# A change to a kernel

A Trainium2 kernel in Tile. Each change is traced through the code before it is run; then its result is given, and at the end why.

## The inputs

From the reference program:

~~~python
kernel_name = 'mk_conv_preact_d4_conv_nchw192_7a8d68'
~~~

The reference program's inputs, by name, type and shape:

~~~text
x: float32 [16, 192, 32, 32]
L0_conv_ln_w: float32 [192]
L0_conv_ln_b: float32 [192]
L0_conv_w_up: float32 [192, 768]
L0_conv_b_up: float32 [768]
L0_conv_conv_k: float32 [384, 4]
L0_conv_conv_b: float32 [384]
L0_conv_w_q: float32 [384, 384]
L0_conv_w_k: float32 [384, 384]
L0_conv_w_i: float32 [1152, 12]
L0_conv_b_i: float32 [12]
L0_conv_w_f: float32 [1152, 12]
L0_conv_b_f: float32 [12]
L0_conv_skip: float32 [384]
L0_conv_mh_w: float32 [384]
L0_conv_mh_b: float32 [384]
L0_conv_w_down: float32 [384, 192]
L0_conv_b_down: float32 [192]
L0_conv_w_lin: float32 [192, 192]
L0_conv_b_lin: float32 [192]
L0_conv_conv2_w: float32 [192, 192, 3, 3]
L0_conv_conv2_b: float32 [192]
L0_conv_bn_g: float32 [192]
L0_conv_bn_b: float32 [192]
L1_conv_preproj_w: float32 [6, 32]
L1_conv_preproj_b: float32 [6]
L1_conv_enc_w: float32 [2, 6, 3]
L1_conv_q_w: float32 [2, 6, 3]
L1_conv_k_w: float32 [2, 6, 3]
L1_conv_q_proj_w: float32 [4, 6]
L1_conv_q_proj_b: float32 [4]
L1_conv_k_proj_w: float32 [4, 6]
L1_conv_k_proj_b: float32 [4]
L1_conv_ln_gamma: float32 [4]
L1_conv_ln_beta: float32 [4]
L1_conv_raw_tau: float32 []
L1_conv_attn_gate: float32 []
L2_conv_w_off: float32 [18, 192, 3, 3]
L2_conv_b_off: float32 [18]
L2_conv_w_def: float32 [192, 1, 3, 3]
L3_conv_w_in: float32 [510, 192, 1, 1]
L3_conv_w_dw: float32 [1020, 1, 3, 3]
L3_conv_fft_w: float32 [510, 1, 1, 2, 2]
L3_conv_w_out: float32 [192, 510, 1, 1]
~~~

## The kernel

This version passes the check below. Parts that the changes do not touch are left out, as marked.

~~~python
import math
from contextlib import ExitStack
from types import SimpleNamespace
import numpy as np
import concourse.bass as bass
import concourse.tile as tile
from concourse import mybir
F32 = mybir.dt.float32
I32 = mybir.dt.int32
AF = mybir.ActivationFunctionType
ALU = mybir.AluOpType
AX = mybir.AxisListType
PSUM = bass.MemoryType.PSUM
ACT = {mybir.EngineType.Activation}
DRAM = bass.MemoryType.DRAM
HW = 1024
HS = 512
def groupstats(nc, pool, mm, cn, x):
    st = pool.tile([96, 2, 2, 6], F32, tag="gnst", name="gnst")
    mv = pool.tile([96, 2, 2], F32, tag="gnmv", name="gnmv")
    for k in range(2):
        for h in range(2):
            nc.vector.bn_stats(st[:, k, h, :], x[k][:, h * HS:(h + 1) * HS])
        nc.vector.bn_aggr(mv[:, k, :], st[:, k, :, :].rearrange("p a b -> p (a b)"))
    yield 1.5
    pg = mm("pgn")
    nc.tensor.matmul(pg[:96, 0:2], cn.g6, mv[:, :, 0], start=True, stop=True)
    yield 1.0
    gm = pool.tile([96, 2], F32, tag="gngm", name="gngm")
    nc.vector.tensor_copy(gm, pg[:96, 0:2])
    dd = pool.tile([96, 2], F32, tag="gndd", name="gndd")
# ... lines 32 to 35 left out
    pv = mm("pgv")
    nc.tensor.matmul(pv[:96, 0:2], cn.g6, dd, start=True, stop=True)
    yield 1.5
    rs = pool.tile([96, 2], F32, tag="gnrs", name="gnrs")
# ... lines 40 to 42 left out
def groupnorm(nc, pool, mm, cn, x, out):
    gm, rs = yield from groupstats(nc, pool, mm, cn, x)
    nm = pool.tile([96, 2], F32, tag="gnnm", name="gnnm")
    nc.vector.scalar_tensor_tensor(nm, gm, -1.0, rs, ALU.mult, ALU.mult)
    yield 1.5
    for k in range(2):
        xk = x[k] if len(out[k].shape) == 2 else x[k].rearrange("p (r w) -> p r w", w=32)
        nc.scalar.activation(out[k], xk, AF.Identity, bias=nm[:, k:k + 1], scale=rs[:, k:k + 1])
V96 = {"bn_g": 0, "bn_b": 1}
V192 = {"ln_w": 0, "ln_b": 1, "b_lin": 2, "b_down": 3, "conv2_b": 4}
V128 = {"b_up": 0, "conv_k": 6, "conv_b": 18, "skip": 21, "mh_w": 24, "mh_b": 27}
def const_cols(nc, pool, cn, vals):
    t = pool.tile([128, len(vals)], F32, name="constcols")
    for j, (name, v) in enumerate(vals):
        nc.vector.memset(t[:, j:j + 1], v)
        setattr(cn, name, t[:, j:j + 1])
def load(nc, pool, ap, name, eng=None):
    t = pool.tile(list(ap.shape), F32, name=name)
    (eng or nc.sync).dma_start(t, ap)
    return t
def weave(streams):
    streams = [[s[2] if len(s) > 2 else 0.0, s[1], s[0]] for s in streams]
    while streams:
        s = min(streams, key=lambda s: s[0])
        try:
            s[0] += next(s[2]) / s[1]
        except StopIteration:
            streams.remove(s)
def phase_a(tc, d, ydram, stats, cn, nb):
    nc = tc.nc
    with ExitStack() as ctx:
        wp = ctx.enter_context(tc.tile_pool(name="a_w", bufs=1))
        pp = ctx.enter_context(tc.tile_pool(name="a_ps", bufs=3, space=PSUM))
        slots = {"pconv": ("cv", 1), "pdown": ("dz", 1), "pz": ("dz", 1)}
        slots.update({n: ("ch", 2) for n in ("pvt", "pkt", "pinter", "pdc", "pintra", "ph")})
        def mm(name):
            tag, bufs = slots.get(name, ("mm", 2))
            return pp.tile([128, 512], F32, tag=tag, name=name, bufs=bufs)
        se = pp.tile([128, 2, 2, 256], F32, tag="se", name="se", bufs=1)
        dp = ctx.enter_context(tc.tile_pool(name="a_d", bufs=1, space=DRAM))
        gd = dp.tile([2 * nb, 4, 12, 128], F32, name="gd")
        qp = ctx.enter_context(tc.tile_pool(name="a_q", bufs=1))
        sctx = ctx.enter_context(ExitStack())
        sp = sctx.enter_context(tc.tile_pool(name="a_s", bufs=1))
# ... lines 87 to 89 left out
        wq = wp.tile([128, 3, 384], F32, name="wq")
        nc.sync.dma_start(wq, d["w_q"].rearrange("(k p) n -> p k n", p=128))
        wk = wp.tile([128, 3, 384], F32, name="wk")
        nc.sync.dma_start(wk, d["w_k"].rearrange("(k p) n -> p k n", p=128))
        wqk = sp.tile([128, 6, 44], F32, name="wqk")
        nc.sync.dma_start(wqk, d["w_if"][0:768].rearrange("(k p) n -> p k n", p=128))
        wif = wp.tile([128, 3, 44], F32, name="wif")
        nc.sync.dma_start(wif, d["w_if"][768:1152].rearrange("(k p) n -> p k n", p=128))
        bif = load(nc, wp, d["b_if"], "bif")
        wdown = wp.tile([128, 3, 256], F32, name="wdown")
        nc.sync.dma_start(wdown, d["w_down"].rearrange("(k p) n -> p k n", p=128))
        wlin = load(nc, wp, d["w_lin"], "wlin")
        wc2 = wp.tile([128, 5, 4, 192], F32, name="wc2")
# ... lines 103 to 108 left out
        ones1 = wp.tile([12, 128], F32, name="ones1")
        nc.vector.memset(ones1, 1.0)
        ones2 = wp.tile([128, 2, 128], F32, name="ones2")
        nc.vector.memset(ones2[:, 0, :], 1.0 / 192.0)
        nc.vector.memset(ones2[:, 1, :], 1.0 / 384.0)
        def c192(n):
            return v192[:, :, V192[n]]
        def c128(n, j):
            o = V128[n] + j
            return v128[:, o:o + 1]
        bup = wp.tile([128, 6], F32, name="bup")
# ... lines 120 to 125 left out
        wup2 = wp.tile([128, 2, 768], F32, name="wup2")
        for k in range(2):
            nc.vector.tensor_scalar_mul(wup2[:, k, :], wup[:, k, :], c192("ln_w")[:, k:k + 1])
        wqT = sp.tile([128, 3, 384], F32, name="wqT")
        nc.sync.dma_start(wqT, d["w_qT"].rearrange("(k p) n -> p k n", p=128))
        wkT = sp.tile([128, 3, 384], F32, name="wkT")
        nc.sync.dma_start(wkT, d["w_kT"].rearrange("(k p) n -> p k n", p=128))
        wg = wp.tile([128, 3, 44], F32, name="wg")
        for m in range(3):
            pb = mm("pwg")
            for k in range(6):
                src = wqT if k < 3 else wkT
                nc.tensor.matmul(pb[:, 0:44], src[:, k % 3, m * 128:(m + 1) * 128], wqk[:, k, :],
                                 start=(k == 0), stop=(k == 5))
            nc.vector.tensor_copy(wg[:, m, :], pb[:, 0:44])
        states = circuits(nc, d, cn, sp, qp)
        sctx.close()
        w0, w1, w2, w3 = (wc2[:, :, j, :] for j in range(4))
# ... lines 144 to 148 left out
        p1 = ctx.enter_context(tc.tile_pool(name="a_1", bufs=1))
        p2 = ctx.enter_context(tc.tile_pool(name="a_2", bufs=2))
        def t512(name):
            return p2.tile([128, HS], F32, tag="t512", name=name, bufs=4)
        v33_ = []
        for i in range(2):
            t = p1.tile([128, 12, 33], F32, name=f"v33{i}")
            nc.vector.memset(t[:, :, 32:33], 1.0)
            v33_.append(t)
        w12 = p1.tile([76, 512], F32, name="w12")
        nc.vector.memset(w12, 0.0)
        qbd = p1.tile([128, 3, 2, 128], F32, name="qbd")
        nc.gpsimd.memset(qbd, 0.0)
        yraw_ = [p1.tile([128, 2, 16, 34], F32, name=f"yraw{i}") for i in range(2)]
        for t in yraw_:
            nc.gpsimd.memset(t, 0.0)
        yt = p1.tile([128, 4, 2, 34, 16], F32, name="yt")
        nc.gpsimd.memset(yt, 0.0)
        bn0 = p1.tile([128, nb, 2, 6], F32, name="bn0")
        bn1 = p1.tile([128, nb, 6], F32, name="bn1")
        cst = p1.tile([128, 3, 132], F32, name="cst")
        SC = 32.0 ** -0.5
        tables = "natural_log_exp_and_others"
        nc.scalar.preload_act_table_set(tables)
        def silu(*aps):
            with tc.manual_schedule(engines=ACT):
                nc.scalar.preload_act_table_set("silu_and_others")
                for ap in aps:
                    nc.scalar.activation(ap, ap, AF.Silu)
                nc.scalar.preload_act_table_set(tables)
        xs = [None] * nb
        prev = SimpleNamespace(xin=None, mc=None)
        def norm192(x):
            st = p2.tile([128, 2, 2, 6], F32, tag="gnst", name="gnst")
            mv = p2.tile([128, 2, 2], F32, tag="gnmv", name="gnmv")
# ... lines 184 to 187 left out
            def groups(name, v):
                p = mm(name)
                for k in range(2):
                    for j, r in ((0, 128), (1, 64)):
                        nc.tensor.matmul(p[:, k:k + 1], g192[:r, j, k, :], v[:r, j:j + 1],
                                         start=(j == 0), stop=(j == 1))
                return p[:, 0:2]
            gm = p2.tile([128, 2], F32, tag="gngm", name="gngm")
            nc.vector.tensor_copy(gm, groups("pgn", mv[:, :, 0]))
            dd = p2.tile([128, 2], F32, tag="gndd", name="gndd")
# ... lines 198 to 200 left out
            rs = p2.tile([128, 2], F32, tag="gnrs", name="gnrs")
# ... lines 202 to 206 left out
        def both(name, w, c0, x):
            p = [mm(name) for _ in range(2)]
            for i in range(2):
                nc.tensor.matmul(p[i], w[:, 0, c0 + i * 128:c0 + (i + 1) * 128], x[:, 0, :], start=True, stop=False)
            for i in range(2):
                r = slice(i * 64, i * 64 + 64)
                nc.tensor.matmul(p[i], w[r, 1, c0 + i * 128:c0 + (i + 1) * 128], x[r, 1, :], start=False, stop=True)
            return p
        def one(name, w, c0, x):
            p = mm(name)
            for k, r in ((0, 128), (1, 64)):
                nc.tensor.matmul(p, w[:r, k, c0:c0 + 128], x[:r, k, :], start=(k == 0), stop=(k == 1))
            return p
        def front(n, o):
            b, hf = n // 2, n % 2
            if hf == 0:
                x = p1.tile([128, 2, HW], F32, tag="x", name="x")
# ... lines 224 to 234 left out
            hn = p2.tile([128, 2, HS], F32, tag="hn", name="hn")
# ... lines 236 to 243 left out
            nc.scalar.activation(rs, rs, AF.Exp, scale=-0.5)
            nc.vector.tensor_mul(hn, hn, rs.unsqueeze(1).to_broadcast([128, 2, HS]))
            yield 9.0
            xin = p2.tile([128, 3, 3 + HS], F32, tag="xin", name="xin")
# ... lines 248 to 252 left out
            xa = p2.tile([128, 3, HS], F32, tag="xa", name="xa")
# ... lines 254 to 265 left out
            lin = p2.tile([128, 2, HS], F32, tag="lin", name="lin")
# ... lines 267 to 275 left out
            gt = p1.tile([44, HS], F32, tag="gt", name="gt")
# ... lines 277 to 279 left out
            gi = p1.tile([12, HS], F32, tag="gi", name="gi")
            nc.vector.tensor_copy(gi, gt[32:44, :])
            gf = gt[0:12, :]
            lf = p1.tile([12, HS], F32, tag="lf", name="lf")
# ... lines 284 to 287 left out
            m_ = p1.tile([12, 1 + HS], F32, tag="m", name="m")
# ... lines 289 to 293 left out
            mc = p2.tile([12, 1], F32, tag="mc", name="mc")
# ... lines 295 to 306 left out
            wt = p1.tile([12, 4, 128], F32, tag="lf", name="wt")
# ... lines 308 to 311 left out
            mch = p1.tile([12, 4], F32, tag="mch", name="mch")
            nc.vector.tensor_copy(mch, w1t[:, :, 0])
            nc.vector.tensor_tensor(w1t, gch, mch.unsqueeze(2).to_broadcast([12, 4, 128]), ALU.add)
            fc = p1.tile([12, 4], F32, tag="fc", name="fc")
# ... lines 316 to 318 left out
            qT = p2.tile([128, 3, HS], F32, tag="qT", name="qT")
            kT = p2.tile([128, 3, HS], F32, tag="kT", name="kT")
            for ct in range(3):
# ... lines 322 to 333 left out
                if ct == 1:
# ... lines 335 to 337 left out
                    wtm = p2.tile([128, 4, 76], F32, tag="wtm", name="wtm")
# ... lines 339 to 343 left out
                    fcb = p2.tile([128, 3, 4], F32, tag="fcb", name="fcb")
# ... lines 345 to 350 left out
        def quotients(c, num, ho):
            cs = slice(c * 128, (c + 1) * 128)
            den = p2.tile([128, 12], F32, tag="den", name="den")
# ... lines 354 to 356 left out
            mu = p2.tile([128, 12], F32, tag="mu", name="mu")
            nc.vector.tensor_reduce(mu, num[:, :, 0:32], AX.X, ALU.add)
            nc.vector.tensor_scalar_mul(mu, mu, 1.0 / 32.0)
            hc = p2.tile([128, 12, 32], F32, tag="hc", name="hc")
# ... lines 361 to 365 left out
            vr = p2.tile([128, 12], F32, tag="vr", name="vr")
# ... lines 367 to 404 left out
        def chunks(n, o):
# ... lines 406 to 409 left out
            for c in range(4):
                cs = slice(c * 128, (c + 1) * 128)
                v33 = v33_[c % 2]
                dm = p2.tile([128, 12, 128], F32, tag="dm", name="dm")
# ... lines 414 to 424 left out
                kw = p1.tile([128, 12, 32], F32, tag="kw", name="kw")
# ... lines 426 to 434 left out
                num = p2.tile([128, 12, 33], F32, tag="num", name="num")
# ... lines 436 to 440 left out
                if not (hf == 1 and c == 3):
# ... lines 442 to 447 left out
                    dc = p1.tile([128, 3, 132], F32, tag="dc", name="dc")
# ... lines 449 to 454 left out
                for ct in range(3):
# ... lines 456 to 462 left out
                    pt = p2.tile([128, 512], F32, tag="pt", name="pt")
# ... lines 464 to 475 left out
                if c == 1:
                    sz = p1.tile([128, 3, HS], F32, tag="sz", name="sz")
# ... lines 478 to 530 left out
        def fronts():
            for n in range(2 * nb):
                yield from front(n, os_[n])
        def recurrences():
            for n in range(2 * nb):
                yield from chunks(n, os_[n])
            yield 3.0
            yield from late.todo
        def convolutions():
            for b in range(nb):
                yield from conv(b)
# ... lines 542 to 546 left out
RV = {"preproj_b": (0, 6), "gamma": (6, 4), "beta": (10, 4), "raw_tau": (14, 1), "gate": (15, 1), "ang": (16, 108)}
def angle_sin(nc, pool, out, v, n, name):
    vi = pool.tile([64, n], I32, name=name + "_i")
    vf = pool.tile([64, n], F32, name=name + "_f")
    nc.vector.tensor_copy(vi, v)
    nc.vector.tensor_copy(vf, vi)
    r = pool.tile([64, n], F32, name=name + "_r")
# ... lines 554 to 561 left out
def circuits(nc, d, cn, p1, p2):
    coef = p2.tile([64, 6, 36], F32, name="q_coef")
    gp, gq, gr, gu, nq, nr = (coef[:, i, :] for i in range(6))
    def gates():
        ang = p1.tile([64, 108], F32, name="ang")
        o, n = RV["ang"]
        nc.sync.dma_start(ang, d["rowvec"][0:1, o:o + n].partition_broadcast(64).rearrange("q o n -> q (o n)"))
        s = p1.tile([64, 108], F32, name="q_s")
        c = p1.tile([64, 108], F32, name="q_c")
        v = p1.tile([64, 108], F32, name="q_v")
        nc.vector.tensor_scalar_mul(v, ang, 0.25 / math.pi)
        angle_sin(nc, p1, s, v, 108, "qs")
        v2 = p1.tile([64, 108], F32, name="q_v2")
# ... lines 575 to 580 left out
        def prod(a, b_, name):
            t = p1.tile([64, 36], F32, name=name)
            nc.vector.tensor_mul(t, a, b_)
            return t
# ... lines 585 to 602 left out
    def fresh(tag="q_st"):
        return p2.tile([64, 3, 64], F32, tag=tag, name="qst", bufs=2)
    def gate(st, i, g):
        hi, lo = 1 << i, 32 >> i
        sc_ = slice(g, g + 1)
        def half(x, b_, comp):
            w = x.rearrange("p c (h b l) -> p (c h) b l", h=hi, b=2)
            return w[:, comp * hi:(comp + 2) * hi, b_, :]
        new = fresh()
        tmp = p2.tile([64, 2, 64], F32, tag="q_tmp", name="qtmp", bufs=1)
# ... lines 613 to 625 left out
    def cnot(st, i, j):
        new = fresh()
        if j == i + 1:
            def part(x, c_, t_):
                return x.rearrange("p k (h c t l) -> p (k h) c t l", h=1 << i, c=2, t=2)[:, :, c_, t_, :]
            def keep(x):
                return x.rearrange("p k (h c m) -> p (k h) c m", h=1 << i, c=2)[:, :, 0, :]
        else:
            def part(x, c_, t_):
                return x.rearrange("p k (t m c) -> p k t m c", t=2, c=2)[:, :, t_, :, c_]
            def keep(x):
                return x.rearrange("p k (m c) -> p (k m) c", c=2)[:, :, 0]
        nc.vector.tensor_copy(keep(new), keep(st))
        nc.vector.tensor_copy(part(new, 1, 0), part(st, 1, 1))
        nc.vector.tensor_copy(part(new, 1, 1), part(st, 1, 0))
        return new
    def pqc(st, which):
        for dpt in range(2):
            for i in range(6):
                st = gate(st, i, which * 12 + dpt * 6 + i)
                yield 1.0
            for i in range(6):
                st = cnot(st, i, (i + 1) % 6)
                if i % 2:
                    yield 0.5
        return st
    def states():
        st = fresh()
        nc.vector.memset(st, 0.0)
        nc.vector.tensor_copy(st[:, 1, :], cn.ident[0:64, 0:64])
        enc = yield from pqc(st, 0)
        ekeep = p2.tile([64, 3, 64], F32, name="q_enc")
        nc.vector.tensor_copy(ekeep, enc)
        for w in range(2):
            st = yield from pqc(ekeep, 1 + w)
            for r in range(2):
                nc.vector.tensor_copy(cn.lqk[r * 64:r * 64 + 64, w, :], st[:, 1:3, :].rearrange("p c l -> p (c l)"))
            yield 1.0
    gates()
    return states()
def phase_b(tc, d, out, ydram, stats, cn, nb):
    nc = tc.nc
    with ExitStack() as ctx:
        wp = ctx.enter_context(tc.tile_pool(name="b_w", bufs=1))
        p1 = ctx.enter_context(tc.tile_pool(name="b_1", bufs=1))
        p2 = ctx.enter_context(tc.tile_pool(name="b_2", bufs=2))
        dp = ctx.enter_context(tc.tile_pool(name="b_d", bufs=1, space=DRAM))
        pp = ctx.enter_context(tc.tile_pool(name="b_ps", bufs=2, space=PSUM))
        def big(name):
            return pp.tile([128, 1024], F32, tag="big", name=name, bufs=2)
        def mm(name):
            return pp.tile([128, 512], F32, tag="mm", name=name, bufs=2)
        def ps(tag):
            return pp.tile([128, 512], F32, tag=tag, name=tag, bufs=1)
        def sb(tag, bufs, n=HW):
            return lambda name: p2.tile([128, n], F32, tag=tag, name=name, bufs=bufs)
        v4, e4, u4 = sb("v4", 5), sb("e4", 3), sb("u4", 3)
        u8 = sb("u8", 2, 2048)
        psit, xp, u384 = sb("psit", 2, HS), sb("xp", 3, HS), sb("u384", 2, 384)
        def pairs(name):
            return p2.tile([128, 2, 192], F32, tag="acc", name=name, bufs=5)
        def xtile(name):
            return p2.tile([96, 2, HW], F32, tag="x", name=name, bufs=2)
        v96 = load(nc, wp, d["v96"], "v96b")
        preproj = load(nc, wp, d["preproj"], "preproj")
        rv = wp.tile([128, 16], F32, name="rv")
        nc.sync.dma_start(rv, d["rowvec"][0:1, 0:16].partition_broadcast(128).rearrange("q o n -> q (o n)"))
        def row(n):
            o, m = RV[n]
            return rv[:, o:o + m]
        zsgn = load(nc, wp, d["zsgn"], "zsgn")
        projT = load(nc, wp, d["projT"], "projT")
        woff = wp.tile([96, 2, 9, 32], F32, name="woff")
        nc.sync.dma_start(woff, d["w_off"].rearrange("(k p) t n -> p k t n", p=96))
        wdef = wp.tile([128, 9, 192], F32, name="wdef")
        nc.sync.dma_start(wdef.rearrange("p t c -> p (t c)"),
                          d["w_def"].partition_broadcast(128).rearrange("q o n -> q (o n)"))
        gridb = wp.tile([128, 8, 18], F32, name="gridb")
        nc.sync.dma_start(gridb.rearrange("p t c -> p (t c)"), d["grid"])
        boff = wp.tile([128, 18], F32, name="boff")
        nc.sync.dma_start(boff, d["b_off"].partition_broadcast(128).rearrange("q n o -> q (n o)"))
        nc.vector.tensor_tensor(gridb, gridb, boff.unsqueeze(1).to_broadcast([128, 8, 18]), ALU.add)
        wdw = wp.tile([128, 24, 4], F32, name="wdw")
        nc.sync.dma_start(wdw[:, :, 0:3], d["w_dw"].rearrange("p (n x) -> p n x", x=3))
# ... lines 710 to 714 left out
        wout = wp.tile([128, 2, 2, 192], F32, name="wout")
        nc.sync.dma_start(wout, d["w_out"])
        win = wp.tile([96, 2, 512], F32, name="win")
        nc.sync.dma_start(win, d["w_in"].rearrange("(k p) a n -> p k (a n)", p=96))
        fft = wp.tile([128, 4, 2, 2], F32, name="fft")
# ... lines 720 to 722 left out
        for w in range(2):
            nc.tensor.matmul(pa[:, w * 4:w * 4 + 4], zsgn, projT[:, w, :], start=True, stop=True)
        amat = wp.tile([128, 2, 52], F32, name="amat")
        nc.vector.memset(amat, 0.0)
        nc.vector.tensor_copy(amat[:, :, 20:24], pa[:, 0:8].rearrange("p (a b) -> p a b", a=2))
        projb = load(nc, wp, d["projb"], "projb")
        tw = wp.tile([128, 8], F32, name="tauw")
# ... lines 730 to 742 left out
        rtau = wp.tile([128, 2], F32, name="rtau")
        nc.vector.reciprocal(rtau[:, 0:1], tw[:, 3:4])
        nc.vector.tensor_scalar_mul(rtau[:, 1:2], rtau[:, 0:1], -1.0)
        nc.vector.tensor_scalar_mul(rtau[:, 0:1], rtau[:, 0:1], 2.0)
        bnst = v4("bnst")[:96, 0:2 * nb * 12].rearrange("p (k b h s) -> p k b h s", k=2, b=nb, h=2)
        nc.sync.dma_start(bnst, stats.rearrange("(k p) b h s -> p k b h s", p=96))
        bn = wp.tile([96, 2, 2], F32, name="bnmv")
        bsc = wp.tile([96, 2], F32, name="bnsc")
        bsh = wp.tile([96, 2], F32, name="bnsh")
        for k in range(2):
            nc.vector.bn_aggr(bn[:, k, :], bnst[:, k, :, :, :].rearrange("p b h s -> p (b h s)"))
        nc.scalar.activation(bsc, bn[:, :, 1], AF.Ln, bias=cn.eps5[:96])
        nc.scalar.activation(bsc, bsc, AF.Exp, scale=-0.5)
        nc.vector.tensor_mul(bsc, bsc, v96[:, :, V96["bn_g"]])
        nc.vector.tensor_mul(bsh, bn[:, :, 0], bsc)
        nc.vector.tensor_sub(bsh, v96[:, :, V96["bn_b"]], bsh)
        xpad = p1.tile([96, 2, 34, 34], F32, name="xpad")
        nc.gpsimd.memset(xpad, 0.0)
        pad = p1.tile([128, 2, 4, 34 * 16], F32, name="pad")
        nc.gpsimd.memset(pad, 0.0)
        vo = [p1.tile([128, 8, 96], F32, name=f"vo{i}") for i in range(2)]
        for t in vo:
            nc.vector.memset(t[:, :, 32:64], 1.0)
        qp, kp = (p1.tile([128, 8, 70], F32, name=name) for name in ("qp", "kp"))
        kt_, qt_ = ([p1.tile([128, HW], F32, name=f"{name}{i}") for i in range(2)] for name in ("kt", "qt"))
        for t in [qp, kp] + kt_ + qt_:
            nc.gpsimd.memset(t, 0.0)
        kd = p1.tile([128, HS], F32, name="kd")
        nc.gpsimd.memset(kd, 0.0)
        for o in (0, 64):
            nc.vector.memset(qp[:, :, o + 4:o + 5], 1.0)
            nc.vector.memset(kp[:, :, o + 5:o + 6], 1.0)
        zero = e4("zero")
        nc.vector.memset(zero[:35, 0:768], 0.0)
        xg = []
        for i in range(2):
            t = dp.tile([1156, 768], F32, name=f"xg{i}")
            nc.sync.dma_start(t[0:4, :], zero[:4, 0:768])
            nc.sync.dma_start(t[1121:1156, :], zero[:35, 0:768])
            xg.append(t)
        xnd = dp.tile([nb, 192, HW], F32, name="xnd")
        mxd = dp.tile([nb * 3, 2, 8 * 128], F32, name="mxd")
        x1d, x2d, x3d = (dp.tile([nb, 192, HW], F32, name=f"x{i}d") for i in range(1, 4))
        def rows(ap):
            return ap.rearrange("p (r w) -> p r w", w=32)
        left = [SimpleNamespace() for _ in range(nb)]
        done = [nb] + [0] * 5
        g = SimpleNamespace(**locals())
        def stream(i, work):
            for b in range(nb):
                assert done[i] > b
                yield from work(g, b, left[b])
                done[i + 1] = b + 1
        nc.scalar.preload_act_table_set("natural_log_exp_and_others")
        weave([(stream(0, vectors), 87.0), (attention(g), 205.8, 1.27), (offsets(g), 140.5, 2.53),
               (gathers(g), 120.0, 2.91), (stream(3, layer3), 136.9, 3.96)])
def vectors(g, b, left):
    nc, cn, p1, p2, d = g.nc, g.cn, g.p1, g.p2, g.d
    big, mm, v4, row = g.big, g.mm, g.v4, g.row
    x = [v4("xb")[:96] for _ in range(2)]
    xn = [v4("y")[:96] for _ in range(2)]
# ... lines 804 to 807 left out
    for k in range(2):
        nc.scalar.activation(xn[k], xn[k], AF.Identity, bias=g.bsh[:, k:k + 1], scale=g.bsc[:, k:k + 1])
        nc.vector.scalar_tensor_tensor(xn[k], xn[k], 0.01, xn[k], ALU.mult, ALU.max)
        xc = x[k].rearrange("p (n c) -> p c n", c=2)
# ... lines 812 to 818 left out
    for tt in range(8):
        for k in range(2):
            nc.tensor.matmul(pq[:, (tt * 2 + k) * 18:(tt * 2 + k) * 18 + 18],
                             xn[k][:, tt * 128:(tt + 1) * 128], g.preproj, start=True, stop=True)
    yield 10.0
    t1, t2 = v4("vec1"), v4("vec2")
    xq = t1[:, 0:288].rearrange("p (n q) -> p n q", q=6)
    nc.vector.tensor_tensor(xq, pq[:, 0:288].rearrange("p (n q) -> p n q", q=6),
                            row("preproj_b").unsqueeze(1).to_broadcast([128, 48, 6]), ALU.add)
    mu = p1.tile([128, 48], F32, tag="xqm", name="xqm")
    nc.vector.tensor_reduce(mu, xq, AX.X, ALU.add)
    nc.vector.tensor_scalar_mul(mu, mu, 1.0 / 6.0)
    nc.vector.tensor_tensor(xq, xq, mu.unsqueeze(2).to_broadcast([128, 48, 6]), ALU.subtract)
    sq = t2[:, 0:288].rearrange("p (n q) -> p n q", q=6)
    nc.vector.tensor_mul(sq, xq, xq)
    sd = p1.tile([128, 48], F32, tag="xqd", name="xqd")
# ... lines 835 to 839 left out
    nc.vector.reciprocal(sd, sd)
    nc.vector.tensor_tensor(xq, xq, sd.unsqueeze(2).to_broadcast([128, 48, 6]), ALU.mult)
    cs = t1[:, 384:960].rearrange("p (g q c) -> p g q c", q=3, c=2)
    csv = cs.rearrange("p g q c -> p (g q) c")
    with g.tc.manual_schedule(engines=ACT):
# ... lines 845 to 851 left out
    yield 10.0
    k4 = t1[:, 0:384].rearrange("p (g a) -> p g a", a=4)
    nc.vector.tensor_tensor(k4.rearrange("p g (a b) -> p g a b", a=2),
                            cs[:, :, 0, :].unsqueeze(3).to_broadcast([128, 96, 2, 2]),
                            cs[:, :, 1, :].unsqueeze(2).to_broadcast([128, 96, 2, 2]), ALU.mult)
    k8 = t2[:, 0:768].rearrange("p (n g a) -> p n g a", g=2, a=8)
    nc.vector.tensor_tensor(k8.rearrange("p n g (a b) -> p (n g) a b", b=2),
                            k4.unsqueeze(3).to_broadcast([128, 96, 4, 2]),
                            cs[:, :, 2, :].unsqueeze(2).to_broadcast([128, 96, 4, 2]), ALU.mult)
    zr = p1.tile([128, HS], F32, tag="zr", name="zr")
    k8v = k8.rearrange("p (t h) g a -> p t h g a", h=6)
    def products(pr):
        psi = v4("psi").rearrange("p (t h a b) -> p t h a b", t=8, h=2, a=8)
        for hh in range(2):
            nc.vector.tensor_tensor(psi[:, :, hh],
                                    k8v[:, :, pr * 2 + hh, 0, :].unsqueeze(3).to_broadcast([128, 8, 8, 8]),
                                    k8v[:, :, pr * 2 + hh, 1, :].unsqueeze(2).to_broadcast([128, 8, 8, 8]), ALU.mult)
        return psi.rearrange("p t h a b -> p t (h a b)")
    psi = products(0)
    for pr in range(3):
        ps = []
        for hf in range(2):
            pt = mm("ppsi")
            for j in range(4):
                nc.tensor.transpose(pt[:, j * 128:(j + 1) * 128], psi[:, hf * 4 + j, :], cn.ident)
            ps.append(g.psit("psiT"))
            nc.scalar.activation(ps[hf], pt, AF.Identity)
            yield 2.0
        prob = {}
        for w in range(2):
            for hf in range(2):
                pc = big("pcirc")
                for hh in range(2):
                    r = slice(hh * 64, hh * 64 + 64)
                    nc.tensor.matmul(pc[:, hh * HS:(hh + 1) * HS], cn.lqk[r, w, :], ps[hf][r, :], start=True, stop=True)
                prob[w, hf] = v4("prob")
                nc.scalar.activation(prob[w, hf], pc, AF.Square)
                yield 2.0
        pz = mm("pz")
        for hh in range(2):
            o = 20 - (pr * 2 + hh) * 4
            for w in range(2):
                for hf in range(2):
                    q = (w * 2 + hf) * 32
                    nc.tensor.matmul(pz[q:q + 32, :], g.amat[:, w, o:o + 32], prob[w, hf][:, hh * HS:(hh + 1) * HS],
                                     start=(hh == 0), stop=(hh == 1))
        yield 3.0
        if pr < 2:
            psi = products(pr + 1)
        if pr == 0:
            nc.scalar.activation(zr, pz, AF.Identity, bias=g.projb)
        else:
            nc.vector.tensor_tensor(zr, zr, pz, ALU.add)
        yield 1.0
    pzt = mm("pzt")
    for j in range(4):
        nc.tensor.transpose(pzt[:, j * 128:(j + 1) * 128], zr[:, j * 128:(j + 1) * 128], cn.ident)
    qk = p2.tile([128, 8, 2, 6, 4], F32, tag="qk", name="qk")
    for w in range(2):
        nc.scalar.activation(qk.rearrange("p (f j) w h d -> p f j w (h d)", f=2)[:, :, :, w, :],
                             pzt.rearrange("p (j w f c) -> p w f j c", j=4, w=2, f=2)[:, w, :, :, 0:24], AF.Identity)
    qf = qk.rearrange("p t w h d -> p (t w h) d")
    m4 = p1.tile([128, 96], F32, tag="m4", name="m4")
    nc.vector.tensor_reduce(m4, qf, AX.X, ALU.add)
    nc.vector.tensor_scalar_mul(m4, m4, 0.25)
    nc.vector.tensor_tensor(qf, qf, m4.unsqueeze(2).to_broadcast([128, 96, 4]), ALU.subtract)
    s4 = t2[:, 0:384].rearrange("p (n d) -> p n d", d=4)
    nc.vector.tensor_mul(s4, qf, qf)
    nc.vector.tensor_reduce(m4, s4, AX.X, ALU.add)
    nc.scalar.activation(m4, m4, AF.Ln, scale=0.25, bias=cn.eps5)
    nc.scalar.activation(m4, m4, AF.Exp, scale=-0.5)
    nc.vector.tensor_tensor(qf, qf, m4.unsqueeze(2).to_broadcast([128, 96, 4]), ALU.mult)
    nc.vector.tensor_tensor(qf, qf, row("gamma").unsqueeze(1).to_broadcast([128, 96, 4]), ALU.mult)
    nc.vector.tensor_tensor(qf, qf, row("beta").unsqueeze(1).to_broadcast([128, 96, 4]), ALU.add)
    kn = t2[:, 0:192].rearrange("p (t h d) -> p t h d", t=8, h=6)
    nc.vector.tensor_mul(kn, qk[:, :, 1], qk[:, :, 1])
    kr = p2.tile([128, 8, 6], F32, tag="kr", name="kr")
    nc.vector.tensor_reduce(kr, kn, AX.X, ALU.add)
    nc.vector.tensor_scalar_mul(kr, kr, g.rtau[:, 1:2])
    left.qk, left.kr = qk, kr
    yield 4.0
def attention(g):
    nc, cn, p2 = g.nc, g.cn, g.p2
    big, e4, row, left = g.big, g.e4, g.row, g.left
    pairs = [(b, pr) for b in range(g.nb) for pr in range(3)]
    def rows_of(src, dst):
        pt = big("paug")
        for j in range(8):
            nc.tensor.transpose(pt[:70, j * 128:(j + 1) * 128], src[:, j, :], cn.ident)
        nc.scalar.activation(dst[:70], pt[:70], AF.Identity)
    def largest(i):
        b, pr = pairs[i]
        assert g.done[1] > b
        qk, kr, vo = left[b].qk, left[b].kr, g.vo[i % 2]
        qp, kp, kT, qT = g.qp, g.kp, g.kt_[i % 2], g.qt_[i % 2]
        xn = g.v4("xn")[:64]
        nc.sync.dma_start(xn, g.xnd[b, pr * 64:pr * 64 + 64, :])
        for hh in range(2):
            h, o = pr * 2 + hh, hh * 64
            nc.vector.tensor_copy(qp[:, :, o:o + 4], qk[:, :, 0, h, :])
            nc.vector.tensor_scalar_mul(kp[:, :, o:o + 4], qk[:, :, 1, h, :], g.rtau[:, 0:1])
            nc.vector.tensor_copy(kp[:, :, o + 4], kr[:, :, h])
        yield 2.0
        rows_of(kp, kT)
        nc.gpsimd.tensor_sub(g.kd[:70], kT[:70, HS:], kT[:70, :HS])
        rows_of(qp, qT)
        yield 3.0
        pv = g.mm("pv").rearrange("p (t h e) -> p t h e", t=8, h=2)
        for tt in range(8):
            nc.tensor.transpose(pv[:, tt].rearrange("p h e -> p (h e)"), xn[:, tt * 128:(tt + 1) * 128],
                                cn.ident[:64, :64])
        for hh in range(2):
            nc.scalar.activation(vo[:, :, hh * 64:hh * 64 + 32], pv[:, :, hh, :], AF.Copy, scale=row("gate"))
        yield 2.0
        mx = p2.tile([128, 2, 8], F32, tag="mx", name="mx")
        for tt in range(8):
            pd, pm = None, None
            for src in (g.kd, kT):
                pm = big("pmax")
                for hh in range(2):
                    r = slice(hh * 64, hh * 64 + 64)
                    nc.tensor.matmul(pm[:, hh * HS:(hh + 1) * HS], qT[r, tt * 128:(tt + 1) * 128], src[r, 0:HS],
                                     start=True, stop=True)
                if pd is None:
                    pd, up = pm, e4("up")
                    nc.scalar.activation(up, pd, AF.Relu)
                    yield 1.2
            for hh in range(2):
                s = slice(hh * HS, (hh + 1) * HS)
                nc.vector.tensor_tensor_reduce(up[:, s], pm[:, s], up[:, s], 1.0, -3e38, ALU.add, ALU.max,
                                               mx[:, hh, tt:tt + 1])
            yield 1.2
        pm = g.mm("pmq")
        nc.tensor.transpose(pm[:16, 0:128], mx.rearrange("p h t -> p (h t)"), cn.ident)
        mr = p2.tile([16, 128], F32, tag="mr", name="mr")
        nc.scalar.activation(mr, pm[:16, 0:128], AF.Identity, scale=-1.0)
        nc.sync.dma_start(g.mxd[i].rearrange("h (t n) -> (h t) n", t=8), mr)
        for hh in range(2):
            nc.sync.dma_start(qT[hh * 64 + 5:hh * 64 + 6, :], g.mxd[i, hh:hh + 1, :])
        yield 1.0
    todo = SimpleNamespace(sums=lambda: None, ends=iter(()))
    def values(i):
        b, pr = pairs[i]
        kT, qT, vo = g.kt_[i % 2], g.qt_[i % 2], g.vo[i % 2]
        for hf in range(2):
            s = slice(hf * HS, (hf + 1) * HS)
            po = []
            def weigh(tt, pe, po=po):
                if tt == 0:
                    po.append(g.ps("pav"))
                for hh in range(2):
                    nc.tensor.matmul(po[0][hh * 64:hh * 64 + 64], vo[:, tt, hh * 32:hh * 32 + 64],
                                     pe[:, hh * HS:(hh + 1) * HS], start=(tt == 0), stop=(tt == 7))
            last = None
            for tt in range(8):
                ps = big("pscore")
                for hh in range(2):
                    r = slice(hh * 64, hh * 64 + 64)
                    nc.tensor.matmul(ps[:, hh * HS:(hh + 1) * HS], kT[r, tt * 128:(tt + 1) * 128], qT[r, s],
                                     start=True, stop=True)
                pe = e4("pexp")
                nc.scalar.activation(pe, ps, AF.Exp)
                yield 1.2
                if tt == 0:
                    todo.sums()
                else:
                    weigh(*last)
                    if tt == 1:
                        yield from todo.ends
                last = tt, pe
                yield 1.2
            pc = p2.tile([128, HS], F32, tag="pavc", name="pavc", bufs=1)
            rd = p2.tile([128, HS], F32, tag="rd", name="rd", bufs=1)
            parts = [(slice(0, 32), slice(32, 64)), (slice(96, 128), slice(64, 96))]
            def sums(last=last, weigh=weigh, po=po, pc=pc, rd=rd):
                weigh(*last)
                nc.scalar.activation(pc, po[0], AF.Identity)
                for num, den in parts:
                    nc.scalar.activation(rd[num, :], pc[den], AF.Ln)
                    nc.scalar.activation(rd[num, :], rd[num, :], AF.Exp, scale=-1.0)
            def ends(hf=hf, s=s, pc=pc, rd=rd):
                if pr + hf == 0:
                    left[b].x = g.xtile("att")
                att = left[b].x
                for hh, (num, den) in enumerate(parts):
                    h = pr * 2 + hh
                    nc.vector.tensor_tensor(att[(h % 3) * 32:(h % 3) * 32 + 32, h // 3, s], pc[num], rd[num, :],
                                            ALU.mult)
                yield 1.0
                if pr + hf == 3:
                    for k in range(2):
                        x1 = g.v4("x1")[:96]
                        nc.sync.dma_start(x1, g.x1d[b, k * 96:k * 96 + 96, :])
                        nc.vector.tensor_add(att[:, k, :], att[:, k, :], x1)
                        nc.sync.dma_start(g.x2d[b, k * 96:k * 96 + 96, :], att[:, k, :])
                        yield 1.5
                    g.done[2] = b + 1
            todo.sums, todo.ends = sums, ends()
    yield from largest(0)
    for i in range(len(pairs)):
        ahead = largest(i + 1) if i + 1 < len(pairs) else iter(())
        for n, cost in enumerate(values(i)):
            yield cost
            if n % 4 < 3:
# ... lines 1056 to 1060 left out
def offsets(g):
    for b in range(g.nb):
        assert g.done[2] > b and g.done[3] + 2 > b
        spent = 0.0
        for cost in layer2_offsets(g, b, g.left[b]):
            spent += cost
            yield cost
        g.done[5] = b + 1
        while spent < 140.0:
            spent += 1.0
            yield 1.0
def gathers(g):
    late = SimpleNamespace(tail=iter(()))
    for b in range(g.nb):
        assert g.done[5] > b
        yield from layer2_gathers(g, b, g.left[b], late)
    yield from late.tail
def layer2_offsets(g, b, left):
    nc, cn, p1, p2, mm = g.nc, g.cn, g.p1, g.p2, g.mm
    xpad, x = g.xpad, left.x
    xg = g.xg[b % 2]
    norm = groupnorm(nc, p2, mm, cn, [x[:, k, :] for k in range(2)],
# ... lines 1083 to 1085 left out
    def table(xt, cr, u, t0, n, q):
        dst = bass.AP(tensor=xg.tensor, offset=xg.offset + (u + 128 * t0 + q) * 768 + cr * 192,
                      ap=[[768, 128 - q], [128 * 768, n], [1, 192]])
        nc.sync.dma_start(dst, xt[q:])
    flat = xpad.rearrange("p k r w -> p k (r w)")
    for t2 in range(5):
        n = min(2, 9 - t2 * 2)
        pv = mm("pxt")
        for j in range(n):
            o = 4 + (t2 * 2 + j) * 128
            for k in range(2):
                nc.tensor.transpose(pv[:, (j * 2 + k) * 96:(j * 2 + k) * 96 + 96], flat[:, k, o:o + 128],
                                    cn.ident[:96, :96])
        xt = g.pairs("xt")
        nc.scalar.activation(xt[:, 0:n, :], pv[:, 0:n * 192].rearrange("p (t c) -> p t c", t=n), AF.Identity)
        for cr, sh in enumerate((0, 1, 34, 35)):
            if sh > 4 and t2 == 0:
                table(xt[:, 0:1, :], cr, 4 - sh, 0, 1, sh - 4)
                table(xt[:, 1:2, :], cr, 4 - sh, 1, 1, 0)
            else:
                table(xt[:, 0:n, :], cr, 4 - sh, t2 * 2, n, 0)
        yield 1.5
    po = mm("poffc")
# ... lines 1109 to 1117 left out
    ot = g.xp("ot")
    nc.scalar.activation(ot, po, AF.Identity)
    yield 2.0
    pf = mm("poff")
    for j in range(4):
        nc.tensor.transpose(pf[:, j * 128:(j + 1) * 128], ot[:, j * 128:(j + 1) * 128], cn.ident)
    yield 4.0
    n = 144
    pos = p1.tile([128, n], F32, tag="pos", name="pos")
# ... lines 1127 to 1131 left out
    fi = p1.tile([128, n], I32, tag="fi", name="fi")
    nc.vector.tensor_copy(fi, pos)
    fl = p1.tile([128, n], F32, tag="fl", name="fl")
    nc.vector.tensor_copy(fl, fi)
    t1 = p1.tile([128, n], F32, tag="t1", name="t1")
    nc.vector.tensor_tensor(t1, fl, pos, ALU.is_gt)
    nc.vector.tensor_sub(fl, fl, t1)
    nc.vector.tensor_sub(pos, pos, fl)
    nc.vector.tensor_scalar(t1, pos, -1.0, 1.0, ALU.mult, ALU.add)
    flv = fl.rearrange("p (n c) -> p n c", c=2)
    iv = p1.tile([128, n // 2], F32, tag="iv", name="iv")
    nc.vector.scalar_tensor_tensor(iv, flv[:, :, 0], 34.0, flv[:, :, 1], ALU.mult, ALU.add)
    ix = p2.tile([128, n // 2], I32, tag="ix", name="ix")
    nc.vector.tensor_scalar_add(ix, iv, 35.0)
    w4 = p2.tile([128, 4, n // 2], F32, tag="w4", name="w4")
    pv_ = pos.rearrange("p (n c) -> p n c", c=2)
    qv_ = t1.rearrange("p (n c) -> p n c", c=2)
    for cr in range(4):
        nc.vector.tensor_mul(w4[:, cr, :], (pv_ if cr // 2 else qv_)[:, :, 0], (pv_ if cr % 2 else qv_)[:, :, 1])
    left.ix, left.w4 = ix, w4
    yield 6.0
def layer2_gathers(g, b, left, late):
    nc, cn, p2, mm = g.nc, g.cn, g.p2, g.mm
    xg, ix, w4 = g.xg[b % 2], left.ix, left.w4
    taps = [(block, t) for block in range(4) for t in range(9)]
    def read(n):
        block, t = taps[n]
        part = []
        for j in range(2):
            c = (block * 2 + j) * 9 + t
            gt = p2.tile([128, 768], F32, tag="gt", name="gt", bufs=6)
            nc.gpsimd.indirect_dma_start(out=gt, out_offset=None, in_=xg,
                                         in_offset=bass.IndirectOffsetOnAxis(ap=ix[:, c:c + 1], axis=0))
            part.append((j, gt, c))
        return part
    def first(part):
        acc = g.pairs("acc")
        for j, gt, c in part:
            nc.scalar.activation(acc[:, j, :], gt[:, 0:192], AF.Copy, scale=w4[:, 0, c:c + 1])
        return acc
    def tail(block, po):
        df = g.u384("df")
        nc.scalar.activation(df, po[:, 0:384], AF.Identity)
        s = slice(block * 256, block * 256 + 256)
        x = g.xp("x2")[:96].rearrange("p (k s) -> p k s", k=2)
        nc.sync.dma_start(x, g.x2d[b, :, s].rearrange("(k p) s -> p k s", p=96))
        yield 1.0
        pt = mm("pdt")[:96].rearrange("p (k s) -> p k s", k=2)
        for k in range(2):
            for j in range(2):
                nc.tensor.transpose(pt[:, k, j * 128:(j + 1) * 128],
                                    df[:, j * 192 + k * 96:j * 192 + k * 96 + 96], cn.ident)
        yield 1.0
        nc.vector.tensor_add(x, x, pt)
        nc.sync.dma_start(g.x3d[b, :, s].rearrange("(k p) s -> p k s", p=96), x)
        if block == 3:
# ... lines 1188 to 1190 left out
    firsts = [first(reads[0])]
    for n, (block, t) in enumerate(taps):
        if n + 2 < len(taps):
            reads.append(read(n + 2))
        acc, part = firsts[n], reads[n]
        for cr in range(1, 4):
            for j, gt, c in part:
                nc.vector.scalar_tensor_tensor(acc[:, j, :], gt[:, cr * 192:(cr + 1) * 192], w4[:, cr, c:c + 1],
                                               acc[:, j, :], ALU.mult, ALU.add)
        nc.vector.tensor_mul(acc, acc, g.wdef[:, t, :].unsqueeze(1).to_broadcast([128, 2, 192]))
        if t == 0:
            yield from late.tail
            po = g.ps("pdef")
        nc.tensor.matmul(po[:, 0:384], cn.ident, acc.rearrange("p j c -> p (j c)"), start=(t == 0), stop=(t == 8))
        yield 1.5
        if n + 1 < len(taps):
# ... lines 1207 to 1210 left out
def layer3(g, b, left):
    nc, cn, p2 = g.nc, g.cn, g.p2
# ... lines 1213 to 1224 left out
    for j in range(2):
        rv_ = sv[j].rearrange("p (k y r w) -> p (k y) r w", k=2, r=2, w=16)
        for i, op in enumerate((ALU.add, ALU.subtract)):
            nc.vector.tensor_tensor(hd[:, i, j, :, :].rearrange("p k (y w) -> p (k y) w", w=16),
                                    rv_[:, :, 0, :], rv_[:, :, 1, :], op)
    yield 7.0
    gm, rs = yield from stats
    nm = p2.tile([96, 2], F32, tag="gnnm", name="gnnm")
    nc.vector.scalar_tensor_tensor(nm, gm, -4.0, rs, ALU.mult, ALU.mult)
    hf_ = hdt.rearrange("p (f k n) -> p f k n", f=4, k=2)
    for k in range(2):
        nc.scalar.activation(hf_[:, 0, k, :], hf_[:, 0, k, :], AF.Identity, bias=nm[:, k:k + 1], scale=rs[:, k:k + 1])
        nc.scalar.activation(hf_[:, 1:4, k, :], hf_[:, 1:4, k, :], AF.Copy, scale=rs[:, k:k + 1])
    yield 2.0
# ... lines 1239 to 1282 left out
            def step(ab, v, dy, out, add, act=False):
                o = ((ab * 2 + gt) * 2 + eo) * 3 + dy
                src, w = g.pad[:, ab, v, dy * 16:dy * 16 + HS], g.wdw[:, o, (1, 2, 0, 3)[v]:(1, 2, 0, 3)[v] + 1]
                if act:
                    nc.scalar.activation(out, src, AF.Copy, scale=w)
                else:
                    nc.vector.scalar_tensor_tensor(out, src, w, add, ALU.mult, ALU.add)
# ... lines 1290 to 1311 left out
    def total(m, s, po):
        xo = g.xp("xo")[:96]
        nc.sync.dma_start(xo, g.x3d[b, m * 96:m * 96 + 96, s])
        xc = xo.rearrange("p (n c) -> p c n", c=2)
        nc.vector.tensor_add(xc, xc, po[:96].rearrange("p (c n) -> p c n", c=2))
        nc.sync.dma_start(g.out[b, m * 96:m * 96 + 96, s], xo)
# ... lines 1318 to 1327 left out
def network(tc, d, out, nb):
    nc = tc.nc
    with ExitStack() as ctx:
        cp = ctx.enter_context(tc.tile_pool(name="c_1", bufs=1))
        dp = ctx.enter_context(tc.tile_pool(name="c_d", bufs=1, space=DRAM))
        cn = SimpleNamespace()
        cn.ident = load(nc, cp, d["ident"], "ident")
        cn.g6 = load(nc, cp, d["g6"], "g6")
        const_cols(nc, cp, cn, [("eps5", 1e-5), ("one", 1.0), ("lnsc", -0.5 * math.log(32.0)), ("hpi", math.pi / 2)])
        cn.lqk = cp.tile([128, 2, 128], F32, name="lqk")
        ydram = dp.tile([nb, 192, 2, HS], F32, name="ydram")
        stats = dp.tile([192, nb, 2, 6], F32, name="stats")
        phase_a(tc, d, ydram, stats, cn, nb)
        phase_b(tc, d, out, ydram, stats, cn, nb)
def pack(inp):
# ... lines 1343 to 1347 left out
    nb = f["x"].shape[0]
    a = {"x": f["x"].reshape(nb, 192, 1024)}
    last = np.r_[0:192, 128:192]
    def parts(v):
        v = v[last]
        return v.reshape(2, 128, *v.shape[1:]).swapaxes(0, 1)
# ... lines 1354 to 1356 left out
    def c128(v):
        return v.reshape(-1, 128).T
# ... lines 1359 to 1388 left out
    pb[:, :, 0:24] = np.tile(np.stack([L1["q_proj_b"], L1["k_proj_b"]])[:, None], (1, 2, 6))
# ... lines 1390 to 1432 left out
def kernel(**inputs):
    import concourse.bacc as bacc
    from concourse.bass_utils import run_bass_kernel_spmd
    arrays = pack(inputs)
    nb = arrays["x"].shape[0]
    nc = bacc.Bacc("TRN2", target_bir_lowering=False, num_devices=1)
    d = {k: nc.dram_tensor(k + "_in", v.shape, F32, kind="ExternalInput").ap() for k, v in arrays.items()}
    out = nc.dram_tensor("out", [nb, 192, HW], F32, kind="ExternalOutput").ap()
    with tile.TileContext(nc) as tc:
        network(tc, d, out, nb)
    r = run_bass_kernel_spmd(nc, [{k + "_in": v for k, v in arrays.items()}], core_ids=[0])
    return r.results[0]["out"].reshape(nb, 192, 32, 32)
~~~

## The check

Each version is built for the chip and then run in the instruction-level simulator with its race detector on. The run must end, and the outputs must be finite and agree with the reference within bounds. A version can fail by a data race, a semaphore race, a deadlock, NaN or inf, wrong values, a read of memory that it has not written, or a refusal by the build. The simulator fills memory that was never written with NaN and refuses most reads of bytes that still belong to an earlier tile. Tile gives a tile its slot at its first write; tiles of one tag take their slots in the order in which the code first writes them, while other ready work may be reordered; a deadlock over slots is found when the kernel is built.

## Change 1, to the kernel above

~~~diff
--- before.py
+++ after.py
@@ -7,6 +7,7 @@
 from concourse import mybir
 F32 = mybir.dt.float32
 I32 = mybir.dt.int32
+BF16 = mybir.dt.bfloat16
 AF = mybir.ActivationFunctionType
 ALU = mybir.AluOpType
 AX = mybir.AxisListType
@@ -763,15 +764,15 @@
         vo = [p1.tile([128, 8, 96], F32, name=f"vo{i}") for i in range(2)]
         for t in vo:
             nc.vector.memset(t[:, :, 32:64], 1.0)
-        qp, kp = (p1.tile([128, 8, 70], F32, name=name) for name in ("qp", "kp"))
-        kt_, qt_ = ([p1.tile([128, HW], F32, name=f"{name}{i}") for i in range(2)] for name in ("kt", "qt"))
-        for t in [qp, kp] + kt_ + qt_:
+        qp, kp, kdp = (p1.tile([128, n, 128], BF16, name=name) for name, n in (("qp", 8), ("kp", 8), ("kdp", 4)))
+        kt_, qt_ = ([p1.tile([128, HW], BF16, name=f"{name}{i}") for i in range(2)] for name in ("kt", "qt"))
+        kd = p1.tile([128, HS], BF16, name="kd")
+        for t in [qp, kp, kdp]:
             nc.gpsimd.memset(t, 0.0)
-        kd = p1.tile([128, HS], F32, name="kd")
-        nc.gpsimd.memset(kd, 0.0)
         for o in (0, 64):
-            nc.vector.memset(qp[:, :, o + 4:o + 5], 1.0)
-            nc.vector.memset(kp[:, :, o + 5:o + 6], 1.0)
+            nc.vector.memset(kp[:, :, o + 45:o + 48], 1.0)
+        identb = wp.tile([128, 128], BF16, name="identb")
+        nc.vector.tensor_copy(identb, cn.ident)
         zero = e4("zero")
         nc.vector.memset(zero[:35, 0:768], 0.0)
         xg = []
@@ -781,7 +782,7 @@
             nc.sync.dma_start(t[1121:1156, :], zero[:35, 0:768])
             xg.append(t)
         xnd = dp.tile([nb, 192, HW], F32, name="xnd")
-        mxd = dp.tile([nb * 3, 2, 8 * 128], F32, name="mxd")
+        mxd = dp.tile([nb * 3, 2, 3, 8 * 128], BF16, name="mxd")
         x1d, x2d, x3d = (dp.tile([nb, 192, HW], F32, name=f"x{i}d") for i in range(1, 4))
         def rows(ap):
             return ap.rearrange("p (r w) -> p r w", w=32)
@@ -906,7 +907,7 @@
     pzt = mm("pzt")
     for j in range(4):
         nc.tensor.transpose(pzt[:, j * 128:(j + 1) * 128], zr[:, j * 128:(j + 1) * 128], cn.ident)
-    qk = p2.tile([128, 8, 2, 6, 4], F32, tag="qk", name="qk")
+    qk = p1.tile([128, 8, 2, 6, 4], F32, tag="qk", name="qk")
     for w in range(2):
         nc.scalar.activation(qk.rearrange("p (f j) w h d -> p f j w (h d)", f=2)[:, :, :, w, :],
                              pzt.rearrange("p (j w f c) -> p w f j c", j=4, w=2, f=2)[:, w, :, :, 0:24], AF.Identity)
@@ -925,36 +926,55 @@
     nc.vector.tensor_tensor(qf, qf, row("beta").unsqueeze(1).to_broadcast([128, 96, 4]), ALU.add)
     kn = t2[:, 0:192].rearrange("p (t h d) -> p t h d", t=8, h=6)
     nc.vector.tensor_mul(kn, qk[:, :, 1], qk[:, :, 1])
-    kr = p2.tile([128, 8, 6], F32, tag="kr", name="kr")
+    kr = p1.tile([128, 8, 6], F32, tag="kr", name="kr")
     nc.vector.tensor_reduce(kr, kn, AX.X, ALU.add)
-    nc.vector.tensor_scalar_mul(kr, kr, g.rtau[:, 1:2])
-    left.qk, left.kr = qk, kr
+    aug = t2[:, 384:864].rearrange("p (t h c) -> p t h c", t=8, h=6)
+    nc.vector.tensor_copy(aug[:, :, :, 0:4], qk[:, :, 0])
+    nc.vector.memset(aug[:, :, :, 4], 1.0)
+    nc.vector.tensor_scalar_mul(aug[:, :, :, 5:9], qk[:, :, 1], g.rtau[:, 0:1])
+    nc.vector.tensor_scalar_mul(aug[:, :, :, 9], kr, g.rtau[:, 1:2])
+    nc.vector.tensor_sub(t2[:, 864:984].rearrange("p (t h c) -> p t h c", t=4, h=6), aug[:, 4:8, :, 5:10],
+                         aug[:, 0:4, :, 5:10])
+    left.parts = p2.tile([128, 3, 600], BF16, tag="parts", name="parts")
+    thirds(nc.vector, t2[:, 384:984], [left.parts[:, i, :] for i in range(3)])
     yield 4.0
+def thirds(eng, x, parts):
+    for i, part in enumerate(parts):
+        eng.tensor_copy(part, x)
+        if i < 2:
+            eng.tensor_sub(x, x, part)
 def attention(g):
     nc, cn, p2 = g.nc, g.cn, g.p2
     big, e4, row, left = g.big, g.e4, g.row, g.left
     pairs = [(b, pr) for b in range(g.nb) for pr in range(3)]
     def rows_of(src, dst):
-        pt = big("paug")
-        for j in range(8):
-            nc.tensor.transpose(pt[:70, j * 128:(j + 1) * 128], src[:, j, :], cn.ident)
-        nc.scalar.activation(dst[:70], pt[:70], AF.Identity)
+        n = src.shape[1]
+        pt = big("paug")[:, 0:n * 128]
+        for j in range(n):
+            nc.tensor.matmul(pt[:, j * 128:(j + 1) * 128], src[:, j, :], g.identb, start=True, stop=True)
+        nc.scalar.activation(dst, pt, AF.Identity)
     def largest(i):
         b, pr = pairs[i]
         assert g.done[1] > b
-        qk, kr, vo = left[b].qk, left[b].kr, g.vo[i % 2]
-        qp, kp, kT, qT = g.qp, g.kp, g.kt_[i % 2], g.qt_[i % 2]
+        parts, vo = left[b].parts, g.vo[i % 2]
+        kT, qT = g.kt_[i % 2], g.qt_[i % 2]
         xn = g.v4("xn")[:64]
         nc.sync.dma_start(xn, g.xnd[b, pr * 64:pr * 64 + 64, :])
         for hh in range(2):
             h, o = pr * 2 + hh, hh * 64
-            nc.vector.tensor_copy(qp[:, :, o:o + 4], qk[:, :, 0, h, :])
-            nc.vector.tensor_scalar_mul(kp[:, :, o:o + 4], qk[:, :, 1, h, :], g.rtau[:, 0:1])
-            nc.vector.tensor_copy(kp[:, :, o + 4], kr[:, :, h])
+            for j in range(3):
+                key = parts[:, j, 0:480].rearrange("p (t h c) -> p t h c", t=8, h=6)[:, :, h, :]
+                diff = parts[:, j, 480:600].rearrange("p (t h c) -> p t h c", t=4, h=6)[:, :, h, :]
+                nc.gpsimd.tensor_copy(g.kp[:, :, o:o + 45].rearrange("p t (i j c) -> p t i j c", i=3, j=3)[:, :, :, j, :],
+                                      key[:, :, 5:10].unsqueeze(2).to_broadcast([128, 8, 3, 5]))
+                nc.gpsimd.tensor_copy(g.kdp[:, :, o:o + 45].rearrange("p t (i j c) -> p t i j c", i=3, j=3)[:, :, :, j, :],
+                                      diff.unsqueeze(2).to_broadcast([128, 4, 3, 5]))
+                nc.gpsimd.tensor_copy(g.qp[:, :, o:o + 45].rearrange("p t (i j c) -> p t i j c", i=3, j=3)[:, :, j],
+                                      key[:, :, 0:5].unsqueeze(2).to_broadcast([128, 8, 3, 5]))
         yield 2.0
-        rows_of(kp, kT)
-        nc.gpsimd.tensor_sub(g.kd[:70], kT[:70, HS:], kT[:70, :HS])
-        rows_of(qp, qT)
+        rows_of(g.kp, kT)
+        rows_of(g.kdp, g.kd)
+        rows_of(g.qp, qT)
         yield 3.0
         pv = g.mm("pv").rearrange("p (t h e) -> p t h e", t=8, h=2)
         for tt in range(8):
@@ -985,9 +1005,12 @@
         nc.tensor.transpose(pm[:16, 0:128], mx.rearrange("p h t -> p (h t)"), cn.ident)
         mr = p2.tile([16, 128], F32, tag="mr", name="mr")
         nc.scalar.activation(mr, pm[:16, 0:128], AF.Identity, scale=-1.0)
-        nc.sync.dma_start(g.mxd[i].rearrange("h (t n) -> (h t) n", t=8), mr)
+        mp = p2.tile([16, 3, 128], BF16, tag="mp", name="mp")
+        thirds(nc.vector, mr, [mp[:, j, :] for j in range(3)])
         for hh in range(2):
-            nc.sync.dma_start(qT[hh * 64 + 5:hh * 64 + 6, :], g.mxd[i, hh:hh + 1, :])
+            nc.sync.dma_start(g.mxd[i, hh].rearrange("j (t n) -> t j n", t=8), mp[hh * 8:hh * 8 + 8])
+        for hh in range(2):
+            nc.sync.dma_start(qT[hh * 64 + 45:hh * 64 + 48, :], g.mxd[i, hh])
         yield 1.0
     todo = SimpleNamespace(sums=lambda: None, ends=iter(()))
     def values(i):
~~~

### Trace

1. Diff, hunk by hunk.
- `BF16` is defined.
- Setup: `qp`, `kp` become bf16 [128, 8, 128]. `kdp` [128, 4, 128] is new. `kt_`, `qt_`, `kd` become bf16 and lose their memsets. Ones go to `kp` columns o+45..o+47. `identb` is added.
- `mxd` becomes bf16 [nb*3, 2, 3, 1024].
- `qk`, `kr` move from `p2` (2 slots) to `p1` (1 slot).
- `vectors`: `aug` sits in `t2[:, 384:864]`, a difference in `t2[:, 864:984]`, and `parts` (bf16, tag "parts", 2 slots) is filled by `thirds`.
- `rows_of`: matmul against `identb` instead of transpose, writing all 128 rows.
- `largest`: GpSimd copies fill `kp`, `kdp`, `qp`. `kd` comes from `kdp`.
- Tail of `largest`: `mr` is split into `mp`, sent through `mxd` to `qT` rows 45..47 and 109..111.

2. `aug` extents. 8·6·10 = 480, so 384..863. The difference is 4·6·5 = 120, so 864..983. `t2` has 1024 columns. Columns 0:4 get q, 4 gets 1.0, 5:9 get k times `rtau[:, 0:1]`, 9 gets `kr` times `rtau[:, 1:2]`: all ten are written. The difference is token tiles 4..7 minus 0..3, which matches the old `kT[:70, HS:]` minus `kT[:70, :HS]`, since HS = 512 is four tiles. `kn` lives in 0:192 and `s4` in 0:384, so neither is overlapped. The earlier `k8` in 0:768 was last read in `products(2)`. Tile orders the overwrite of 384:768 after that read.

3. `thirds`. Part 0 is the bf16 rounding of x, x becomes the residue, part 1 rounds that, and part 2 rounds the next residue. Three 8-bit significands cover fp32's 24. The subtraction has an fp32 and a bf16 SBUF input, both at partition 0, with an fp32 output exactly in place. The Trainium skill says VectorE computes in fp32 and converts operands on load. There is no PSUM input. No quadrant mismatch arises. `parts[:, i, :]` and `t2[:, 384:984]` are both [128, 600], so every byte of `parts` is written.

4. Column layout of the operands. `kp` view `(i j c)` with j fixed receives key part j repeated over i. `qp` view `[:, :, j]` fixes i = j and repeats over the inner j. So kp[i,j] = k_j and qp[i,j] = q_i, and the dot product sums all nine pairs, giving (Σq_i)(Σk_j). Are the shapes equal? For `kp`: [128, 8, 3, 5] against `key[:, :, 5:10]` broadcast to [128, 8, 3, 5]. For `kdp`: [128, 4, 3, 5]. For `qp`: [128, 8, 3, 5] from `key[:, :, 0:5]`. All agree, with three free dimensions each. The operands are in SBUF, so GpSimd may touch them. Cross-core staleness would need a partition move; each copy keeps its partitions, and the consumer is TensorE behind a Tile semaphore.

5. Do the constants line up? The old `qp` column 4 was 1 against `kr`; now c = 4 of the query is 1 (parts 1, 0, 0) against the key's column 9, the scaled `kr`. Old `kp` column 5 was 1 against the max row; now `kp` columns 45..47 and 109..111 are 1, outside the rewritten 0:45 and 64:109. In `kdp` these stay 0, correct for a difference of two ones. In `qp` they stay 0, so the max passes add nothing from them. The remaining columns 48..63 and 112..127 are zero from the memset. The vector memset of ones overlaps the GpSimd memset of `kp`, an overlap Tile tracks as WAW.

6. `rows_of`. `src.shape[1]` is 8, 4, 8. `src[:, j, :]` is [128, 128] and stationary, `identb` is the moving operand, so the output is src.T in fp32, exact for bf16 values. Each 128-column output lies in one bank: j = 3 ends at 512 and j = 4 starts the next. Every matmul has `start=True`, which clears has_written bits over the bank. Does that damage earlier columns? The PSUM page of the Trainium skill says only bits are cleared, not data, and nothing accumulates here. The activation reads [128, n·128], exactly what was written, and writes all of `kT`, `kd` or `qT`. Converting a value already representable in bf16 is exact.

7. Missing memsets. `kt_[0]`, `qt_[0]` and `kd` are first read by the `pmax` matmuls after all three `rows_of` calls, and all 128 rows are written. For i = 1 the other pair is written likewise. No unwritten read. For later pairs, overwriting `kd`, `kp`, `qp` waits for earlier readers through tracked accesses.

8. Score matmuls. Both operands are bf16, K = 64 at partition 0 or 64, N = 512, one bank each, fp32 output. `vo` and `pe` stay fp32 together, so no pair mixes dtypes. `relu(q·kd) + q·k` still gives the larger of two keys.

9. Max path. Rows of `mr` are h·8+t. `mp[hh*8:hh*8+8]` is [8, 3, 128]; `g.mxd[i, hh]` viewed `"j (t n) -> t j n"` is [8, 3, 128]. Reading back [3, 1024] into `qT` rows hh·64+45..47 matches. Both sides are bf16, so no cast on the sync queue. DMA start partitions 8 and 45 are arbitrary but these DMA copies have no quadrant rule. The DRAM tile's write-then-read is tracked by Tile, as is the WAR on `qT` against the `pmax` matmuls. The three thirds times ones rebuild −max.

10. Slots. `qk` and `kr` with one slot: are there later readers? The only printed cross-function readers were in `largest` and are gone; the remaining readers end before `yield 4.0`. The release depends on nothing downstream. `parts` has two slots and is last read by `largest` of pair 3b+2, as `qk` was. By the weave rates, vectors of b+2 end near time b+3, while that read is traced before b+2.3, so it precedes the reuse in code order. A third `paug` in sequence on two "big" slots is drained by its own activation before the next reuse; no circular wait.

11. Space in bytes per partition. Old: 4480 + 16384 + 2048 = 22912. New: 4096 + 1024 + 8192 + 1024 + 256 + 7200 (`parts`) + 1536 (`mp`) = 23328, less 960 for `qk`/`kr` = 22368. It shrinks. PSUM tags are unchanged.

12. Names: `g = SimpleNamespace(**locals())` follows `kdp`, `kd`, `identb`, so `g.kdp`, `g.identb` exist. Omitted lines of `attention` and `vectors` are not judged.

13. Weighing: no fault was found. The riskiest new access is the `pmax` read of `kT`/`qT`/`kd` without memsets, closed by `nc.scalar.activation(dst, pt, AF.Identity)` over all 128 rows. A residual risk lies in a builder rule on mixed dtypes. A pass is expected.

Verdict before the run: it passes the check (chance of passing: 88 in 100).

### Result

The version passed the check. It also gave the right result on a Trainium2 chip.

## Why change 1 passed

A near version deadlocked:

~~~text
DeadlockException: Deadlock detected!
Tile prob_20802 (needed by I-20803, InstActivation from kernel.py::889) is waiting for a slot of tag 'v4' of pool 'b_2' (bufs=5); all of that tag's slots are held by prob_20787, prob_20792, prob_20797, vec1_20739, vec2_20740.
If the tiles on a line above must be live at the same time, raise bufs= for their tag or give some of them another tag.
  line 1464, in kernel: with tile.TileContext(nc) as tc:
~~~

From that version to this one:

~~~diff
--- before.py
+++ after.py
@@ -929,13 +929,13 @@
     kr = p1.tile([128, 8, 6], F32, tag="kr", name="kr")
     nc.vector.tensor_reduce(kr, kn, AX.X, ALU.add)
-    aug = t1[:, 0:480].rearrange("p (t h c) -> p t h c", t=8, h=6)
+    aug = t2[:, 384:864].rearrange("p (t h c) -> p t h c", t=8, h=6)
     nc.vector.tensor_copy(aug[:, :, :, 0:4], qk[:, :, 0])
     nc.vector.memset(aug[:, :, :, 4], 1.0)
     nc.vector.tensor_scalar_mul(aug[:, :, :, 5:9], qk[:, :, 1], g.rtau[:, 0:1])
     nc.vector.tensor_scalar_mul(aug[:, :, :, 9], kr, g.rtau[:, 1:2])
-    nc.vector.tensor_sub(t1[:, 480:600].rearrange("p (t h c) -> p t h c", t=4, h=6), aug[:, 4:8, :, 5:10],
+    nc.vector.tensor_sub(t2[:, 864:984].rearrange("p (t h c) -> p t h c", t=4, h=6), aug[:, 4:8, :, 5:10],
                          aug[:, 0:4, :, 5:10])
     left.parts = p2.tile([128, 3, 600], BF16, tag="parts", name="parts")
-    thirds(nc.vector, t1[:, 0:600], [left.parts[:, i, :] for i in range(3)])
+    thirds(nc.vector, t2[:, 384:984], [left.parts[:, i, :] for i in range(3)])
     yield 4.0
 def thirds(eng, x, parts):
~~~

The tightest place is tag `v4`, with five slots (`sb("v4", 5)`). In each `pr` trip, `prob[w, hf] = v4("prob")` makes four tiles. All four stay live until the `pz` matmuls, whose loop over `w` and `hf` comes after all four have been written. `t2` must also stay live: `k8` in it feeds `products(2)`, and `s4` and `kn` use it after the loop. That makes 4 + 1 = 5, so nothing else allocated from `v4` may stay live until the fourth `prob` of a trip is written and the `pz` matmuls have read all four.

This version writes `aug` and the difference into `t2[:, 384:984]`. The last printed use of `t1` is then the read of `cs` that builds `k8`, before the `pr` loop, so its slot can be released. The `psi` slot is free once its transposes have read it.

The near version put `aug` at `t1[:, 0:480]` after the loop, which kept `vec1` live throughout. The message shows exactly that: `vec1_20739`, `vec2_20740` and three `prob` tiles hold all five slots, and `prob_20802` waits. The three held `prob` tiles cannot be released before `pz`, and `pz` needs the fourth. The rule comes from the message (five slots, all held) together with the code's lifetimes. Which `pr` trip it was is not named; likely the first.

The run on the chip passed as well.

The trace in hindsight. The forecast was right, but the trace never reached the deciding risk. Step 2 checked which columns of `t2` were free, and no step counted the `v4` slots. Step 10 treated only `qk`, `kr`, `parts` and `big`. The support for the pass is therefore partial: steps 3 to 9 do close the layout, precision and unwritten-row questions.

Step 11 is false: "less 960 for `qk`/`kr` = 22368". One slot of `qk` is 8·2·6·4·4 = 1536 bytes and one of `kr` is 8·6·4 = 192, so 1728 is saved. The new sum is 23328 − 1728 = 21600, still below 22912.

The timing of `parts` in step 10 rested on the weave's rates, with parts of `vectors` and `attention` left out. The result settles that doubt and the mixed-dtype doubt of step 13 for this version.

To carry over. When a change reuses a scratch tile after a loop, count that tile as live through the whole loop. Add the tiles of the same tag that the loop must hold together, and compare the sum with `bufs`.
